# A change to a kernel

A Trainium2 kernel in raw Bass. Each change is traced through the code before it is run; then its result is given, and at the end why.

## The inputs

The reference program's inputs, by name, type and shape:

~~~text
L0_attn_x: float32 [32, 256, 128]
L0_attn_norm_gamma: float32 [128]
L0_attn_norm_beta: float32 [128]
L0_attn_in_w: float32 [128, 768]
L0_attn_in_b: float32 [768]
L0_attn_conv_w: float32 [256, 1, 3]
L0_attn_conv_b: float32 [256]
L0_attn_A_log: float32 [256, 64]
L0_attn_B_p: float32 [256, 64]
L0_attn_C_p: float32 [256, 64]
L0_attn_D_p: float32 [256]
L0_attn_out_w: float32 [256, 128]
L0_attn_out_b: float32 [128]
L0_ffn_gate_w: float32 [16, 128]
L0_ffn_Wg: float32 [16, 256, 128]
L0_ffn_Wu: float32 [16, 256, 128]
L0_ffn_Wd: float32 [16, 128, 256]
L0_ffn_Ws_g: float32 [256, 128]
L0_ffn_Ws_u: float32 [256, 128]
L0_ffn_Ws_d: float32 [128, 256]
L1_attn_qkv_w: float32 [128, 384]
L1_attn_qkv_b: float32 [384]
L1_attn_gate_w: float32 [128, 128]
L1_attn_gate_b: float32 [128]
L1_attn_ln_g: float32 [128]
L1_attn_ln_b: float32 [128]
L1_ffn_gate_w: float32 [128, 8]
L1_ffn_gate_b: float32 [8]
L1_ffn_w1: float32 [8, 128, 512]
L1_ffn_b1: float32 [8, 512]
L1_ffn_w2: float32 [8, 512, 128]
L1_ffn_b2: float32 [8, 128]
L1_ffn_ws1: float32 [128, 512]
L1_ffn_bs1: float32 [512]
L1_ffn_ws2: float32 [512, 128]
L1_ffn_bs2: float32 [128]
L2_attn_W_dq: float32 [128, 32]
L2_attn_W_uq: float32 [32, 128]
L2_attn_W_dkv: float32 [128, 32]
L2_attn_W_uk: float32 [32, 128]
L2_attn_W_uv: float32 [32, 128]
L2_attn_W_o: float32 [128, 128]
L2_ffn_base_W: float32 [128, 128]
L2_ffn_base_b: float32 [128]
L2_ffn_shared_A: float32 [16, 128]
L2_ffn_shared_B: float32 [128, 16]
L2_ffn_routed_A: float32 [6, 16, 128]
L2_ffn_routed_B: float32 [6, 128, 16]
L2_ffn_router_W: float32 [6, 128]
L2_ffn_router_b: float32 [6]
L3_attn_W_in: float32 [128, 128]
L3_attn_b_in: float32 [128]
L3_attn_W_out: float32 [128, 128]
L3_attn_b_out: float32 [128]
L3_attn_decay: float32 []
L3_attn_mix: float32 []
L3_ffn_in_proj_w: float32 [384, 128]
L3_ffn_in_proj_b: float32 [384]
L3_ffn_out_proj_w: float32 [128, 128]
L3_ffn_out_proj_b: float32 [128]
L3_ffn_ln1_g: float32 [128]
L3_ffn_ln1_b: float32 [128]
L3_ffn_ln2_g: float32 [128]
L3_ffn_ln2_b: float32 [128]
L3_ffn_w_group: float32 [128, 4]
L3_ffn_b_group: float32 [4]
L3_ffn_w_expert: float32 [4, 128, 2]
L3_ffn_b_expert: float32 [4, 2]
L3_ffn_w1: float32 [8, 128, 256]
L3_ffn_b1: float32 [8, 256]
L3_ffn_w2: float32 [8, 256, 128]
L3_ffn_b2: float32 [8, 128]
~~~

## The kernel

This version passes the check below. Parts that the changes do not touch are left out, as marked.

~~~python
from contextlib import ExitStack, contextmanager
import concourse.bass as bass
from concourse import mybir
from concourse.alu_op_type import AluOpType as ALU
ACT = mybir.ActivationFunctionType
AX = mybir.AxisListType.X
F32 = mybir.dt.float32
BF16 = mybir.dt.bfloat16
I32 = mybir.dt.int32
ds = bass.ds
P = 128
NB, SEQ, D = 32, 256, 128
TPB = SEQ // P
NT = NB * TPB
UT = 4
U = UT * P
NU = NT // UT
EPS = 1e-5
INNER, NSTATE = 256, 64
CB = INNER // P
# ... lines 21 to 24 left out
NH, HD = 16, 8
# ... lines 26 to 46 left out
OFF, NPACK = {}, 0
# ... lines 48 to 53 left out
        self.semaphores, self.name, self.per, self.held = semaphores, name, per, None
# ... lines 55 to 61 left out
    def now(self, i, k):
        return self.sem, i * self.per + (self.held[1] + k)
# ... lines 64 to 84 left out
class SlotSignal(Signal):
    def __init__(self, semaphores, name, per, u, of):
        super().__init__(semaphores, name, per)
        self.u, self.of = u, of
    def raises(self, steps):
        return self.per * len(range(self.u, steps, self.of))
# ... lines 91 to 113 left out
def build(nc, x_in, pack_in, maskb_in, w0_in, w1_in, w3_in, out, ktab, ychan, q_stack, k_stack, ones_rows, v_ones,
          m_parts, xs1, xs3, ys):
    ctx = ExitStack()
    with ctx:
# ... lines 118 to 122 left out
        def sb(name, shape, dt=F32, stack=ctx):
            return stack.enter_context(nc.sbuf_tensor(name, shape, dt))
        def bank(name, stack, n=1):
            return stack.enter_context(nc.psum_tensor(name, [P, n, 512], F32))
# ... lines 127 to 138 left out
        ident = c("ident")
        loaded = sem("loaded")
# ... lines 141 to 143 left out
        chained = sem("chained")
# ... lines 145 to 159 left out
        def link(dve, ins):
            n_chain[0] += 1
            ins.then_inc(chained, 1)
            dve.wait_ge(chained, n_chain[0])
# ... lines 164 to 207 left out
        for t, nf, choices in (("e1", F1 // P, 2), ("e3", F3 // P, 1)):
            per = NT * choices // (NU // 2)
            moes[t] = (
# ... lines 211 to 213 left out
                ([SlotSignal(pool, f"{t}_row_tiles{g}", 16, 0, 8) for g in range(4)], sig(t + "_weights", 1), sig(t + "_turned", 1),
                 sig(t + "_kept", 1), sig(t + "_tile_hidden", nf), sig(t + "_tile_acted", nf), sig(t + "_tile_out", 1),
                 SlotSignal(pool, t + "_empty", 2, 0, 8), SlotSignal(pool, t + "_keys", 2, 0, 8), sig(t + "_biased", 1), sig(t + "_result", 1)))
# ... lines 217 to 225 left out
        projections = {t: (Front(t, 1), dict(
            {k: sig(f"{t}_{k}", n) for k, n in (("kept", 1), ("pr", 2), ("hi", 2), ("r1", 2),
                                               ("mid", 2), ("lo", 2), ("v", 1), ("vc", 1))},
            stored=[SlotSignal(pool, f"{t}_stored{j}", 96, j, 3) for j in range(3)],
# ... lines 230 to 239 stand in the diff
            @block.sync
            def _(sp):
                sp.dma_start(pack[:, :], pack_in).then_inc(loaded, 16)
                sp.wait_ge(loaded, 16)
# ... lines 244 to 246 left out
        def count(dve, src, first, n, *written):
            dve.wait_ge(*written)
            for t in range(n):
                dve.bn_stats(bn6[:, ds(first + t, 1), :], src[:, ds(first + t, 1), :])
        def stats(src, twice=False):
            with nc.Block() as block:
# ... lines 253 to 280 left out
                def _(act):
                    act.wait_ge(chained, k0 + 8)
                    act.activation(rstd[:, :], tmpa[:, :], ACT.Sqrt).then_inc(acted, 1)
                    if twice:
                        act.wait_ge(chained, k0 + 8 + 5 + 4)
                        act.activation(rstd2[:, :], tmpa[:, :], ACT.Sqrt).then_inc(acted, 1)
        def norm_tiles(dve, done, dst, src, first, n, r, ready_to_write, extra=None):
# ... lines 288 to 293 left out
            ins.then_inc(done.sem, 1)
        def turn_tiles(pe, done, ps, nrm, n, *waits):
# ... lines 296 to 299 left out
            ins.then_inc(done.sem, 1)
        SI, SJ = 8, SEQ // 8
        QUAD = P // 4
        rows_of = ((2, xs1), (1, xs3))
        with ExitStack() as st:
# ... lines 305 to 307 left out
            far = sb("k_far", [P, P, SI], stack=st)
# ... lines 309 to 313 left out
            k_zero = sb("k_zero", [P, CB, P], stack=st)
# ... lines 315 to 320 left out
            with nc.Block() as block:
# ... lines 322 to 354 left out
                def _(pe):
# ... lines 356 to 362 left out
                    half = at_col[:, :, :, :].rearrange("p b (h q) j -> p (b h) (q j)", h=2)
# ... lines 364 to 417 left out
        with ExitStack() as st_u:
# ... lines 419 to 503 left out
            with ExitStack() as st:
                GC = 8
# ... lines 506 to 619 left out
                    def added(n, j, r):
                        dve.wait_ge(*c_biased.now(n, 1))
                        dve.wait_ge(*c_out.now(n, 1))
                        xs = x_res[:, ds(n * UT, UT), :]
                        dve.tensor_tensor(xs, xs, ps_o[:, j, :].rearrange("p (t d) -> p t d", t=UT), ALU.add
                                          ).then_inc(c_x.sem, 1)
                        count(dve, x_res, n * UT, UT, *c_x.now(n, 1))
# ... lines 627 to 680 left out
        def route(tag, src, weights, bias, n_out, logits, h_all=None, affine=None, fetch=None):
# ... lines 682 to 753 left out
        NG = NB // 8
# ... lines 755 to 876 left out
                        def at(i, n):
                            return xe[:, ds(i * (2 * NB * CAP) + n * 512, 512)]
# ... lines 879 to 976 left out
                            def added(n, j, r):
                                dve.wait_ge(*f_o.now(n, 1))
                                xs = x_res[:, ds(n * TPB, TPB), :]
                                dve.tensor_tensor(xs, xs, ps_o[:, 0, 0:SEQ].rearrange("p (t d) -> p t d", t=TPB),
                                                  ALU.add).then_inc(f_x.sem, 1)
                                count(dve, x_res, n * TPB, TPB, *f_x.now(n, 1))
# ... lines 983 to 1104 left out
                    def added(b, j, r):
                        dve.wait_ge(*l_rec.now(b, 1))
                        for t in range(TPB):
                            xs = x_res[:, ds(b * TPB + t, 1), :].rearrange("p o d -> p (o d)")
                            ins = dve.scalar_tensor_tensor(xs, ov[:, t, 0:D], den[:, t:t + 1], xs, ALU.mult, ALU.add)
                        ins.then_inc(l_x.sem, 1)
# ... lines 1111 to 1133 left out
                    def scores(b, j, r):
                        pe.wait_ge(*l_qk.now(b, 1))
                        pe.wait_ge(*l_am.last(b, 1))
                        pe.matmul(ps_a[:, 0, 0:SEQ], qk[j][:, 1, 0:P], qk[j][:, 0, :], start=True, stop=True)
                        pe.matmul(ps_a[:, 0, SEQ:SEQ + P], qk[j][:, 1, P:SEQ], qk[j][:, 0, P:SEQ], start=True, stop=True
                                  ).then_inc(l_a.sem, 1)
                    def weigh(b, j, r):
                        pe.wait_ge(*l_am.now(b, 1))
                        pe.wait_ge(*l_vc.now(b, 1))
                        pe.wait_ge(*l_x.last(b, 1))
                        pe.matmul(ps_o[:, 0, 0:VW], am[j][:, 0:P], v1[j][:, 0, :], start=True, stop=True)
                        pe.matmul(ps_o[:, 0, VW:2 * VW], am[j][:, P:SEQ], v1[j][:, 0, :], start=True, stop=False)
                        pe.matmul(ps_o[:, 0, VW:2 * VW], am[j][:, SEQ:SEQ + P], v1[j][:, 1, :], start=False, stop=True
                                  ).then_inc(l_o.sem, 1)
# ... lines 1148 to 1420 left out
                            def weights(n, j):
                                at = nc.values_load(place[0:1, ds(n, 1)], engines=(mybir.EngineType.DVE,), min_val=0,
                                                    max_val=(n_exp - 1) * wc,
                                                    skip_runtime_bounds_check_because="an expert's number times its width")
                                dve.wait_ge(*e_y.now(n, -3))
                                dve.tensor_scalar(wt[j % 4][:, :], w[:, :, :].rearrange("p e w -> p (e w)")[:, ds(at, wc)],
                                                  1.0, None, ALU.mult).then_inc(e_w.sem, 1)
# ... lines 1428 to 1510 left out
        def collect(tag, choices, acc):
            loads, adds = collects[tag]
            S = len(loads)
            with ExitStack() as st:
                CT = 2 * UT
# ... lines 1516 to 1549 left out
        with ExitStack() as st1:
            h_all = sb("h_all1", [P, NT * P], stack=st1)
            s1, s2 = (sb(f"m1_sel{j}", [P, NT, E1], stack=st1) for j in range(2))
# ... lines 1553 to 1580 left out
        def project(tag, src, w, keep=None):
            fr, s = projections[tag]
            with ExitStack() as st:
# ... lines 1584 to 1593 left out
                with pool.loop_block(NU) as block:
                    k_set = n_chain[0] + S
                    @block.vector
                    def _(dve):
# ... lines 1598 to 1602 left out
                        def split(n, j, r):
                            for m in range(2):
                                dve.wait_ge(*s["hi"].now(n, m + 1))
                                dve.wait_ge(*s["lo"].ago(n, m + 1, S))
                                if w["b"][m] is None:
                                    dve.tensor_tensor(rest[j][:, m, :], ps_qk[:, m, :], parts[j][:, m, 0, :],
                                                      ALU.subtract).then_inc(s["r1"].sem, 1)
# ... lines 1610 to 1613 left out
                        def split_on(n, j, r):
                            for m in range(2):
                                dve.wait_ge(*s["mid"].now(n, m + 1))
                                dve.tensor_tensor(parts[j][:, m, 2, :], rest[j][:, m, :], parts[j][:, m, 1, :],
                                                  ALU.subtract).then_inc(s["lo"].sem, 1)
                            dve.wait_ge(*s["v"].now(n, 1))
                            dve.wait_ge(*s["v_stored"][j].last(r, 16))
                            to, got = v1[j][:, :, :, 0:HD], ps_v[:, 0, :].rearrange("p (t h e) -> p t h e", t=UT, h=NH)
# ... lines 1622 to 1638 left out
                    def _(pe):
                        def turn(n, j, r):
                            turn_tiles(pe, fr.tps, ps_t[:, 0, :], nrm[j], UT, fr.nrm.now(n, 1), fr.hT.last(n, 1))
                        def project(n, j, r):
# ... lines 1643 to 1648 left out
                            for t in range(UT):
                                dst = ps_v[:, 0, t * D:(t + 1) * D]
# ... lines 1651 to 1654 left out
                    def _(act):
                        def turned(n, j, r):
                            act.wait_ge(*fr.tps.now(n, 1))
                            act.wait_ge(*s["v"].ago(n, 1, S))
                            act.activation(hT[j][:, :], ps_t[:, 0, :], ACT.Copy).then_inc(fr.hT.sem, 1)
# ... lines 1660 to 1668 left out
                        def second_part(n, j, r):
                            for m in range(2):
                                act.wait_ge(*s["r1"].now(n, m + 1))
                                act.activation(parts[j][:, m, 1, :], rest[j][:, m, :], ACT.Copy).then_inc(s["mid"].sem, 1)
                        staggered(act, NU, S, (1, first_part), (0, turned), (1, second_part))
                    @block.sync
                    def _(sp):
                        sp.wait_ge(chained, k_set)
                        def store(n, j, r):
                            sp.wait_ge(*s["lo"].now(n, 2))
                            row = 0
                            for i in range(3):
                                to = [d.rearrange("h e a t -> (h e) a t")[:, row:row + 3 - i, ds(n * U, U)]
                                      for d in (q_stack, k_stack)]
                                sp.dma_start(to[0], parts[j][:, 0, 0:3 - i, :]).then_inc(s["stored"][j].sem, 16)
                                sp.dma_start(to[1], parts[j][:, 1, i:i + 1, :].to_broadcast([P, 3 - i, U])
# ... lines 1685 to 1691 left out
                        for j in range(S):
                            last = len(range(j, NU, S)) - 1
                            sp.wait_ge(*s["stored"][j].now(last, PARTS))
# ... lines 1695 to 1730 stand in the diff
                    with eng.Fori(0, (NB - 4) // SLOTS) as i:
                        for v in range(1, SLOTS + 1):
                            step(i * SLOTS + v, v % SLOTS, i + v // SLOTS, first=True, turn=True, body=True, tail=True)
                    for b in range(NB - 3, NB + 1):
                        step(b, b % SLOTS, b // SLOTS, first=b + 2 < NB, turn=b + 1 < NB, body=b < NB, tail=True)
                def ahead(u, r, n):
# ... lines 1737 to 1743 stand in the diff
                            sp.dma_start(msk[:, :], maskb_in).then_inc(loaded, 16)
                        sp.wait_ge(chained, k_zero)
                        for u in range(SLOTS):
                            sp.dma_start(sk[u][KR:KM, :, :], ones_rows).then_inc(ones_in[n_att], 16)
                        def load(b, u):
                            cols = ds(b * SEQ, SEQ)
                            up = s["loaded"][u].sem
                            sp.dma_start(sq[u][0:KR, :, :], q_stack.rearrange("h e a t -> (e a) h t")[:, :, cols]
                                         ).then_inc(up, 16)
                            sp.dma_start(sk[u][0:KR, :, :], k_stack.rearrange("h e a t -> (e a) h t")[:, :, cols]
                                         ).then_inc(up, 16)
                            sp.dma_start(sq[u][KR:KM, :, :], zrow[:, :, :]).then_inc(up, 16)
                            sp.dma_start(vb[u][:, :, :, :].rearrange("p t h e -> p t (h e)"),
                                         v_ones[ds(b * TPB, TPB)].rearrange("t p w -> p t w")).then_inc(up, 16)
                        def step(b, u, r, first, turn, body, tail):
                            if first and tail and not (isinstance(b, int) and b + 3 >= NB):
# ... lines 1760 to 1768 stand in the diff
                            load(b, b)
                        run(sp, step)
                    @block.vector
                    def _(dve):
                        link(dve, dve.memset(zrow[:, :, :], 0.0))
# ... lines 1774 to 1972 stand in the diff
            w_qkv = sb("w_qkv2", [P, 3, D], stack=st2)
            with ExitStack() as st:
                w_turned = sb("w_turned2", [64, D], stack=st)
                ps_w = bank("w_ps2", st, 4)
                with nc.Block() as block:
                    k0, p0 = n_chain[0], n_pe[0]
                    @block.tensor
                    def _(pe):
                        pe_done(pe.transpose(ps_w[0:64, 0, 0:D], c("wlow"), ident))
                        pe.wait_ge(chained, k0 + 1)
                        pe.matmul(ps_w[:, 1, 0:D], w_turned[0:32, :], c("wuq", rows=32), start=True, stop=True)
                        for n, name in ((1, "wuk"), (2, "wuv")):
                            first = OFF[name][0]
# ... lines 1986 to 1998 left out
        with ExitStack() as st2:
# ... lines 2000 to 2003 left out
            with ExitStack() as st:
                s1, s2, ex = (sb(f"m2_sel{j}", [P, NT, E2], stack=st) for j in range(3))
                m1, m2, t1 = (sb(f"m2_t{j}", [P, NT], stack=st) for j in range(3))
                with nc.Block() as block:
# ... lines 2008 to 2023 left out
                    def _(act):
                        act.wait_ge(chained, k0 + 3)
                        act.activation(ex[:, :, :], ex[:, :, :], ACT.Exp).then_inc(acted, 1)
            with ExitStack() as st:
# ... lines 2028 to 2033 left out
                ps_o = bank("m_ps_o", st, S)
                with pool.loop_block(NU) as block:
                    k_set = n_chain[0] + S
                    @block.vector
                    def _(dve):
# ... lines 2039 to 2050 left out
                        def added(n, j, r):
                            xs = x_res[:, ds(n * UT, UT), :]
                            dve.wait_ge(*m_o.now(n, 1))
                            dve.tensor_tensor(xs, xs, ps_o[:, j, :].rearrange("p (t d) -> p t d", t=UT), ALU.add
                                              ).then_inc(m_x.sem, 1)
                            count(dve, x_res, n * UT, UT, *m_x.now(n, 1))
                        staggered(dve, NU, S, (0, combined), (2, added))
                    @block.tensor
                    def _(pe):
# ... lines 2060 to 2067 left out
                        def turn(n, j, r):
# ... lines 2069 to 2094 left out
        with ExitStack() as st:
# ... lines 2096 to 2105 left out
            ps_o = bank("s_ps_o", st, S)
            with pool.loop_block(NU) as block:
                k_set = n_chain[0] + 3 + S
                @block.vector
                def _(dve):
# ... lines 2111 to 2131 left out
                    def added(n, j, r):
                        xs = x_res[:, ds(n * UT, UT), :]
                        dve.wait_ge(*s_biased.now(n, 1))
                        dve.wait_ge(*s_o.now(n, 1))
                        dve.tensor_tensor(xs, xs, ps_o[:, j, :].rearrange("p (t d) -> p t d", t=UT), ALU.add
                                          ).then_inc(s_x.sem, 1)
                        count(dve, x_res, n * UT, UT, *s_x.now(n, 1))
# ... lines 2139 to 2156 left out
                    def project_out(n, j, r):
                        pe.wait_ge(*s_sc.now(n, 2))
                        pe.wait_ge(*s_x.ago(n, 1, S))
                        for t in range(UT):
                            o = ps_o[:, j, t * D:(t + 1) * D]
                            ins = pe.matmul(o, state[j][:, t // TPB, (t % TPB) * P:(t % TPB + 1) * P], c("wout3"),
                                            start=True, stop=True)
                        ins.then_inc(s_o.sem, 1)
# ... lines 2165 to 2270 left out
def kernel(**inputs):
# ... lines 2272 to 2363 left out
    ktab = nc.dram_tensor("ktab", (INNER, P + SEQ), F32).ap()
    ychan = nc.dram_tensor("ychan", (INNER, NB, SEQ), F32).ap()
# ... lines 2366 to 2368 left out
    m_parts = nc.dram_tensor("m_parts", (3, NH, SEQ), BF16).ap()
# ... lines 2370 to 2374 left out
~~~

## The check

Each version is built for the chip and then run in the instruction-level simulator with its race detector on. The run must end, and the outputs must be finite and agree with the reference within bounds. A version can fail by a data race, a semaphore race, a deadlock, NaN or inf, wrong values, a read of memory that it has not written, or a refusal by the build. The simulator fills memory that was never written with NaN and refuses most reads of bytes that still belong to an earlier tile. The race detector takes semaphore waits and drains, with what follows from them, as order. Queue order serves between TensorE's matmuls and transposes, except in the row-tile case below; on another engine it does not order a compute instruction's write after an earlier compute instruction's read, whatever the distance. It also counts as data races, when nothing orders them, two engines on one PSUM bank and 32-partition quadrant, reads included; two matmuls from different row tiles of one tiling mode into one bank and quadrant; and two Pool instructions in which different Q7 cores both read or both write the same 16 partitions, the cores being counted from each operand's start partition. A wait on an engine's compute instruction covers its earlier compute instructions. Most reads of SBUF or PSUM bytes last written under another tensor's name are refused, padding included.

## Change 1, to the kernel above

~~~diff
--- before.py
+++ after.py
@@ -230,10 +230,10 @@
             v_stored=[SlotSignal(pool, f"{t}_v_stored{j}", 16, j, 3) for j in range(3)])) for t in ("p2", "p3")}
         attns = {t: dict(
             {k: sig(f"{t}_{k}", n) for k, n in (
-                ("s1", NH), ("mx", NH), ("nm", 1), ("mt", 1), ("mhi", 1), ("mr", 1), ("mmid", 1), ("mlo", 1), ("mout", 16),
-                ("min", 16), ("s2", NH), ("ex", NH), ("pv", 4), ("ev", 4), ("tu", 4), ("rec", 4), ("on", 4), ("ot", 1),
+                ("s1", units), ("mx", units), ("mf", 1), ("ms", 3), ("ml", 1), ("mt", 1), ("mc", 1), ("mout", 16), ("min", 16),
+                ("vp", 2), ("s2", NH), ("ex", NH), ("pv", 4), ("ev", 2), ("tu", 2), ("rec", 2), ("on", 2), ("ot", 1),
                 ("otc", 1), ("out", 1), ("x", 1))},
-            loaded=[SlotSignal(pool, f"{t}_loaded{u}", 64, u, 4) for u in range(4)]) for t in ("h2", "h3")}
+            loaded=[SlotSignal(pool, f"{t}_loaded{u}", 64, u, 4) for u in range(4)]) for t, units in (("h2", 6), ("h3", 8))}
         z_s, z_n, z_g, z_a = sig("z_shifted", 1), sig("z_normed", 1), sig("z_gain", 1), sig("z_done", 1)
         z_d = [SlotSignal(pool, f"z_stored{j}", 16, j, 6) for j in range(6)]
         with nc.Block() as block:
@@ -1695,36 +1695,46 @@
                             sp.wait_ge(*s["v_stored"][j].now(last, 16))
         HG = 4
         GROUPS = NH // HG
+        BLOCKS = GROUPS // 2
         SLOTS = 4
+        VW = HD + 1
         def attend(tag, causal, dst, w):
             s = attns[tag]
             n_att = list(attns).index(tag)
             scale = HD ** -0.5
-            VW = HD + 1
+            SW = SEQ + P if causal else TPB * SEQ
+            UNITS = s["mx"].per
             def at(name, b, k):
                 return s[name].now(b, k)
+            def head(h):
+                g, j = h // HG, h % HG
+                return 8 * (g // 2) + 2 * j + g % 2
             with ExitStack() as st:
                 sq = [sb(f"{tag}_sq{u}", [P, NH, SEQ], BF16, stack=st) for u in range(SLOTS)]
                 sk = [sb(f"{tag}_sk{u}", [P, NH, SEQ], BF16, stack=st) for u in range(SLOTS)]
                 zrow = sb(f"{tag}_zrow", [KM - KR, NH, SEQ], BF16, stack=st)
                 vb = [sb(f"{tag}_vb{u}", [P, TPB, NH, VW], stack=st) for u in range(SLOTS)]
-                mx = sb(f"{tag}_mx", [P, NH, TPB], stack=st)
-                nm = sb(f"{tag}_nm", [P, TPB, NH], stack=st)
-                mpart = sb(f"{tag}_mpart", [NH, 3, SEQ], BF16, stack=st)
-                mrest = sb(f"{tag}_mrest", [NH, SEQ], stack=st)
-                pt = [sb(f"{tag}_pt{n}", [P, HG, TPB, SEQ], stack=st) for n in range(2)]
-                sums = [sb(f"{tag}_sums{n}", [P, SEQ], stack=st) for n in range(2)]
-                rec = sb(f"{tag}_rec", [P, TPB, HG], stack=st)
+                vp = [sb(f"{tag}_vp{n}", [P, TPB, NH, 32], stack=st) for n in range(2)]
+                nm = [sb(f"{tag}_nm{n}", [P, NH, TPB], stack=st) for n in range(2)]
+                mpart = sb(f"{tag}_mpart", [P, TPB, 3, NH], BF16, stack=st)
+                mrest = sb(f"{tag}_mrest", [P, TPB, NH], stack=st)
+                mT = sb(f"{tag}_mT", [3 * NH, SEQ], BF16, stack=st)
+                pt = [sb(f"{tag}_pt{n}", [P, HG, SW], stack=st) for n in range(2)]
+                sums = [sb(f"{tag}_sums{n}", [P, SEQ], stack=st) for n in range(BLOCKS)]
+                rec = sb(f"{tag}_rec", [P, TPB, 8], stack=st)
                 on = sb(f"{tag}_on", [P, TPB, NH, HD], stack=st)
                 oT = sb(f"{tag}_oT", [P, SEQ], stack=st)
+                identb = sb(f"{tag}_identb", [P, P], BF16, stack=st)
+                zero = sb(f"{tag}_zero", [P, 1], stack=st)
                 if causal:
+                    far = [sb(f"{tag}_far{n}", [P, NH], stack=st) for n in range(2)]
                     msk = sb(f"{tag}_msk", [P, 3 * P], stack=st)
                     mskb = sb(f"{tag}_mskb", [P, 3 * P], BF16, stack=st)
-                ps_1 = bank(f"{tag}_ps_1", st, 2)
-                ps_2 = bank(f"{tag}_ps_2", st, 3)
-                ps_o = bank(f"{tag}_ps_o", st)
-                ps_s = bank(f"{tag}_ps_s", st)
-                ps_m = bank(f"{tag}_ps_m", st)
+                ps_1 = bank(f"{tag}_ps_1", st, 4)
+                ps_2 = bank(f"{tag}_ps_2", st, 2)
+                ps_of = bank(f"{tag}_ps_o", st)
+                ps_mf = bank(f"{tag}_ps_m", st)
+                ps_o, ps_m = ps_of[:, 0, 0:SEQ], ps_mf[:, 0, 0:SEQ]
                 def run(eng, step):
                     for b in range(-2, 1):
                         step(b, b % SLOTS, b // SLOTS, first=True, turn=b >= -1, body=b >= 0, tail=False)
@@ -1737,7 +1747,7 @@
                     return (u + n) % SLOTS, r + (u + n) // SLOTS
                 with pool.loop_block(NB) as block:
                     k_zero = n_chain[0] + 2 * SLOTS + 1
-                    k_set = k_zero + (2 if causal else 1)
+                    k_set = k_zero + (5 if causal else 4)
                     @block.sync
                     def _(sp):
                         if causal:
@@ -1760,9 +1770,9 @@
                                 sp.wait_ge(*at("pv", b, 0))
                                 load(b + 3, ahead(u, r, 3)[0])
                             if turn:
-                                sp.wait_ge(*at("mlo", b + 1, 1))
+                                sp.wait_ge(*at("mc", b + 1, 1))
                                 sp.wait_ge(*at("min", b + 1, 0))
-                                sp.dma_start(m_parts.rearrange("a h t -> h a t"), mpart[:, :, :]).then_inc(s["mout"].sem, 16)
+                                sp.dma_start(m_parts.rearrange("a h t -> (a h) t"), mT[:, :]).then_inc(s["mout"].sem, 16)
                                 sp.wait_ge(*at("mout", b + 1, 16))
                                 sp.dma_start(sq[ahead(u, r, 1)[0]][KR:KM, :, :], m_parts).then_inc(s["min"].sem, 16)
                         for b in range(SLOTS):
@@ -1774,199 +1784,260 @@
                         for u in range(SLOTS):
                             link(dve, dve.memset(sq[u][:, :, :], 0.0))
                             link(dve, dve.memset(sk[u][:, :, :], 0.0))
-                        link(dve, dve.memset(ps_o[:, :, :], 0.0))
+                        for n in range(2):
+                            link(dve, dve.memset(vp[n][:, :, :, :], 0.0))
+                        link(dve, dve.memset(zero[:, :], 0.0))
+                        link(dve, dve.tensor_copy(identb[:, :], ident))
                         if causal:
                             dve.wait_ge(loaded, 32)
                             link(dve, dve.tensor_copy(mskb[:, :], msk[:, :]))
-                        def maximum(b, h):
-                            dve.wait_ge(*at("s1", b, h + 1))
-                            if h == 0:
-                                dve.wait_ge(*at("nm", b, 0))
-                            sv = ps_1[:, h % 2, :].rearrange("p (q k) -> p q k", q=TPB)
-                            if causal:
-                                dve.tensor_reduce(mx[:, h, 0:1], sv[:, 0, 0:P], AX, ALU.max)
-                                dve.tensor_reduce(mx[:, h, 1:2], sv[:, 1, :], AX, ALU.max).then_inc(s["mx"].sem, 1)
+                        def maximum(b, u, k):
+                            n = u % 2
+                            dve.wait_ge(*at("s1", b, k + 1))
+                            if k == 0:
+                                dve.wait_ge(*at("ml", b, -1))
+                            pair = ps_1[:, 2 * (k % 2):2 * (k % 2) + 2, :]
+                            if not causal:
+                                to, got = nm[n][:, 2 * k:2 * k + 2, :], pair.rearrange("p o (q c) -> p o q c", q=TPB)
+                            elif k % 3 < 2:
+                                h0 = 8 * (k // 3) + HG * (k % 3)
+                                to = nm[n][:, h0:h0 + HG, :].rearrange("p h q -> p q h")
+                                got = pair.rearrange("p o (h c) -> p o h c", h=HG)
                             else:
-                                dve.tensor_reduce(mx[:, h, :], sv, AX, ALU.max).then_inc(s["mx"].sem, 1)
-                        def norm(b, g):
-                            tv = ps_s[:, 0, 0:SEQ].rearrange("p (q j e) -> p q j e", q=TPB, j=HG)
-                            dve.wait_ge(*at("tu", b, g + 1))
-                            dve.wait_ge(*at("on", b, g))
+                                to = far[n][:, 8 * (k // 3):8 * (k // 3) + 8].rearrange("p (o h) -> p o h", o=2)
+                                got = pair.rearrange("p o (h c) -> p o h c", h=HG)
+                            dve.tensor_reduce(to, got, AX, ALU.max, negate=True).then_inc(s["mx"].sem, 1)
+                        def norm(b, k):
+                            tv = ps_m.rearrange("p (q h e) -> p q h e", q=TPB, e=16)
+                            dve.wait_ge(*at("tu", b, k + 1))
+                            dve.wait_ge(*at("on", b, k))
                             dve.reciprocal(rec[:, :, :], tv[:, :, :, HD]).then_inc(s["rec"].sem, 1)
-                            dve.wait_ge(*at("rec", b, g + 1))
-                            if g == 0:
+                            dve.wait_ge(*at("rec", b, k + 1))
+                            if k == 0:
                                 dve.wait_ge(*at("ot", b, 0))
-                            dve.tensor_tensor(on[:, :, HG * g:HG * (g + 1), :], tv[:, :, :, 0:HD],
-                                              rec[:, :, :].unsqueeze(3).to_broadcast([P, TPB, HG, HD]), ALU.mult
+                            dve.tensor_tensor(on[:, :, 8 * k:8 * (k + 1), :], tv[:, :, :, 0:HD],
+                                              rec[:, :, :].unsqueeze(3).to_broadcast([P, TPB, 8, HD]), ALU.mult
                                               ).then_inc(s["on"].sem, 1)
+                        def added(b):
+                            dve.wait_ge(*at("out", b, 1))
+                            xd = dst[:, ds(b * TPB, TPB), :]
+                            dve.tensor_tensor(xd, xd, ps_m.rearrange("p (t d) -> p t d", t=TPB), ALU.add
+                                              ).then_inc(s["x"].sem, 1)
                         def step(b, u, r, first, turn, body, tail):
-                            for g in range(GROUPS):
-                                for j in range(HG):
-                                    if j == 2 and g == 1 and turn:
-                                        dve.wait_ge(*at("mhi", b + 1, 1))
-                                        dve.wait_ge(*at("mlo", b + 1, 0))
-                                        dve.tensor_tensor(mrest[:, :], ps_m[0:NH, 0, 0:SEQ], mpart[:, 0, :], ALU.subtract
-                                                          ).then_inc(s["mr"].sem, 1)
-                                    if j == 2 and g == 3 and tail:
-                                        dve.wait_ge(*at("out", b - 1, 1))
-                                        xd = dst[:, ds((b - 1) * TPB, TPB), :]
-                                        dve.tensor_tensor(xd, xd, ps_m[:, 0, 0:SEQ].rearrange("p (t d) -> p t d", t=TPB),
-                                                          ALU.add).then_inc(s["x"].sem, 1)
-                                    if j == 3 and g < 2 and tail:
-                                        norm(b - 1, g + 2)
-                                    if j == 3 and g >= 2 and body:
-                                        norm(b, g - 2)
-                                    if first:
-                                        maximum(b + 2, HG * g + j)
+                            for k in range(UNITS):
+                                if first:
+                                    maximum(b + 2, u, k)
+                                if k == 0 and tail:
+                                    norm(b - 1, 0)
+                                if k == (2 if causal else 3) and tail:
+                                    norm(b - 1, 1)
+                                if k == UNITS - 2 and tail:
+                                    added(b - 1)
+                            if first and causal:
+                                dve.wait_ge(*at("mx", b + 2, UNITS))
+                                dve.tensor_tensor(nm[u % 2][:, :, 1], nm[u % 2][:, :, 1], far[u % 2][:, :], ALU.min
+                                                  ).then_inc(s["mf"].sem, 1)
                             if tail:
                                 count(dve, dst, (b - 1) * TPB, TPB, *at("x", b - 1, 1))
-                            if first:
-                                dve.wait_ge(*at("mx", b + 2, NH))
-                                dve.wait_ge(*at("mt", b + 2, 0))
-                                dve.tensor_scalar(nm[:, :, :].rearrange("p q h -> p h q"), mx[:, :, :], -1.0, None, ALU.mult
-                                                  ).then_inc(s["nm"].sem, 1)
                         run(dve, step)
                     @block.gpsimd
                     def _(gp):
+                        gp.wait_ge(chained, k_set)
+                        def split_max(b, n):
+                            neg, done = nm[n][:, :, :].rearrange("p h q -> p q h"), s["ms"]
+                            none = zero[:, 0:1].unsqueeze(2).to_broadcast([P, TPB, NH])
+                            gp.wait_ge(*(at("mf", b, 1) if causal else at("mx", b, UNITS)))
+                            gp.wait_ge(*at("mt", b, 0))
+                            gp.tensor_tensor(mpart[:, :, 0, :], neg, none, ALU.add).then_inc(done.sem, 1)
+                            gp.wait_ge(*at("ms", b, 1))
+                            gp.tensor_tensor(mrest[:, :, :], neg, mpart[:, :, 0, :], ALU.subtract).then_inc(done.sem, 1)
+                            gp.wait_ge(*at("ms", b, 2))
+                            gp.tensor_tensor(mpart[:, :, 1, :], mrest[:, :, :], none, ALU.add).then_inc(done.sem, 1)
+                            gp.wait_ge(*at("ms", b, 3))
+                            gp.tensor_tensor(mpart[:, :, 2, :], mrest[:, :, :], mpart[:, :, 1, :], ALU.subtract
+                                             ).then_inc(s["ml"].sem, 1)
+                        def spread_values(b, u, r):
+                            n = u % 2
+                            gp.wait_ge(*s["loaded"][u].now(r, 64))
+                            for half in range(2):
+                                heads = slice(half, NH, 2)
+                                gp.tensor_tensor(vp[n][:, :, heads, 16 * half:16 * half + VW], vb[u][:, :, heads, :],
+                                                 zero[:, 0:1].unsqueeze(2).unsqueeze(3).to_broadcast([P, TPB, NH // 2, VW]), ALU.add
+                                                 ).then_inc(s["vp"].sem, 1)
                         def step(b, u, r, first, turn, body, tail):
                             if turn:
-                                gp.wait_ge(*at("mmid", b + 1, 1))
-                                gp.tensor_tensor(mpart[:, 2, :], mrest[:, :], mpart[:, 1, :], ALU.subtract
-                                                 ).then_inc(s["mlo"].sem, 1)
+                                nxt = ahead(u, r, 1)
+                                split_max(b + 1, nxt[0] % 2)
+                                if tail:
+                                    gp.wait_ge(*at("pv", b, 0))
+                                spread_values(b + 1, *nxt)
                         run(gp, step)
                     @block.tensor
                     def _(pe):
                         pe.wait_ge(chained, k_set)
                         pe.wait_ge(ones_in[n_att], 16 * SLOTS)
+                        def unit_free(b, u, r, k):
+                            if k == 0:
+                                pe.wait_ge(*s["loaded"][u].now(r, 64))
+                            pe.wait_ge(*at("mx", b, k - 1))
                         def max_scores(b, u, r, h):
-                            if h == 0:
-                                pe.wait_ge(*s["loaded"][u].now(r, 64))
-                            pe.wait_ge(*at("mx", b, h - 1))
+                            if h % 2 == 0:
+                                unit_free(b, u, r, h // 2)
                             for q in range(TPB):
-                                nk = (q + 1) * P if causal else SEQ
-                                o = ps_1[:, h % 2, q * SEQ:q * SEQ + nk]
-                                ins = pe.matmul(o, sq[u][:, h, q * P:(q + 1) * P], sk[u][:, h, 0:nk],
-                                                start=True, stop=not causal)
-                                if causal:
-                                    ins = pe.matmul(o[:, q * P:nk], mskb[:, 0:P], mskb[:, P:2 * P],
-                                                    start=False, stop=True)
-                            ins.then_inc(s["s1"].sem, 1)
+                                ins = pe.matmul(ps_1[:, h % 4, q * SEQ:(q + 1) * SEQ], sq[u][:, h, q * P:(q + 1) * P],
+                                                sk[u][:, h, :], start=True, stop=True)
+                            if h % 2:
+                                ins.then_inc(s["s1"].sem, 1)
+                        def near_scores(b, u, h, to, q):
+                            o = to[:, (h % HG) * P:(h % HG + 1) * P]
+                            pe.matmul(o, sq[u][:, h, q * P:(q + 1) * P], sk[u][:, h, q * P:(q + 1) * P], start=True, stop=False)
+                            return pe.matmul(o, mskb[:, 0:P], mskb[:, P:2 * P], start=False, stop=True)
+                        def near_heads(b, u, r, half, part, heads, q):
+                            k = 3 * half + part
+                            h0 = 8 * half + HG * part
+                            if heads[0] == 0 and q == 0:
+                                unit_free(b, u, r, k)
+                            for j in heads:
+                                ins = near_scores(b, u, h0 + j, ps_1[:, 2 * (k % 2) + q, :], q)
+                            if heads[-1] == HG - 1 and q == TPB - 1:
+                                ins.then_inc(s["s1"].sem, 1)
+                        def far_heads(b, u, r, half, part):
+                            k = 3 * half + 2
+                            if part == 0:
+                                unit_free(b, u, r, k)
+                            for j in range(HG):
+                                ins = pe.matmul(ps_1[:, 2 * (k % 2) + part, j * P:(j + 1) * P],
+                                                sq[u][:, 8 * half + HG * part + j, P:2 * P],
+                                                sk[u][:, 8 * half + HG * part + j, 0:P], start=True, stop=True)
+                            if part == 1:
+                                ins.then_inc(s["s1"].sem, 1)
+                        def masked_max_scores(b, u, r, h):
+                            half, i = h // 8, h % 8
+                            if i == 0:
+                                near_heads(b, u, r, half, 0, (0, 1, 2, 3), 0)
+                            if i == 1:
+                                near_heads(b, u, r, half, 0, (0, 1, 2, 3), 1)
+                            if i == 2:
+                                near_heads(b, u, r, half, 1, (0, 1), 0)
+                            if i == 3:
+                                near_heads(b, u, r, half, 1, (2, 3), 0)
+                            if i == 4:
+                                near_heads(b, u, r, half, 1, (0, 1, 2, 3), 1)
+                            if i == 5:
+                                far_heads(b, u, r, half, 0)
+                            if i == 7:
+                                far_heads(b, u, r, half, 1)
                         def scores(b, u, h):
                             if h == 0:
                                 pe.wait_ge(*at("min", b, 16))
-                            pe.wait_ge(*at("ex", b, h - 2 if h else 0))
-                            for t in range(TPB):
-                                q0 = t * P if causal else 0
-                                o = ps_2[:, h % 3, t * SEQ:(t + 1) * SEQ]
-                                ins = pe.matmul(o[:, q0:], sk[u][:, h, t * P:(t + 1) * P], sq[u][:, h, q0:],
-                                                start=True, stop=not causal)
-                                if causal:
-                                    ins = pe.matmul(o[:, q0:q0 + P], mskb[:, 0:P], mskb[:, 2 * P:3 * P],
-                                                    start=False, stop=True)
+                            pe.wait_ge(*at("ex", b, h - 1))
+                            o, hd = ps_2[:, h % 2, :], head(h)
+                            if causal:
+                                pe.matmul(o[:, 0:SEQ], sk[u][:, hd, 0:P], sq[u][:, hd, :], start=True, stop=False)
+                                pe.matmul(o[:, 0:P], mskb[:, 0:P], mskb[:, 2 * P:3 * P], start=False, stop=True)
+                                pe.matmul(o[:, SEQ:SW], sk[u][:, hd, P:2 * P], sq[u][:, hd, P:], start=True, stop=False)
+                                ins = pe.matmul(o[:, SEQ:SW], mskb[:, 0:P], mskb[:, 2 * P:3 * P], start=False, stop=True)
+                            else:
+                                for t in range(TPB):
+                                    ins = pe.matmul(o[:, t * SEQ:(t + 1) * SEQ], sk[u][:, hd, t * P:(t + 1) * P], sq[u][:, hd, :],
+                                                    start=True, stop=True)
                             ins.then_inc(s["s2"].sem, 1)
-                        def weigh(b, u, g):
-                            pe.wait_ge(*at("ex", b, HG * (g + 1)))
-                            pe.wait_ge(*at("ev", b, g))
-                            for t in range(TPB):
-                                q0 = t * P if causal else 0
-                                for j in range(HG):
-                                    o = ps_o[32 * j:32 * j + VW, 0, q0:SEQ]
-                                    ins = pe.matmul(o, vb[u][:, t, HG * g + j, :], pt[g % 2][:, j, t, q0:], start=(t == 0),
-                                                    stop=(t == TPB - 1), skip_group_check=True)
-                            ins.then_inc(s["pv"].sem, 1)
-                        def turn_sums(b, g):
-                            pe.wait_ge(*at("ev", b, g + 1))
-                            pe.wait_ge(*at("on", b, g))
+                        def weigh(b, u, g, t):
+                            if t == 0:
+                                pe.wait_ge(*at("ex", b, HG * (g + 1)))
+                                if g % 2 == 0:
+                                    pe.wait_ge(*at("ev", b, g // 2))
+                                if g == 0:
+                                    pe.wait_ge(*at("vp", b, 2))
+                            q0 = t * P if causal else 0
+                            for j in range(HG):
+                                ins = pe.matmul(ps_o[32 * j:32 * (j + 1), q0:], vp[u % 2][:, t, head(HG * g + j), :],
+                                                pt[g % 2][:, j, t * SEQ:(t + 1) * SEQ - q0],
+                                                start=(g % 2 == 0 and t == 0), stop=(g % 2 == 1 and t == TPB - 1),
+                                                skip_group_check=True)
+                            if t == TPB - 1:
+                                ins.then_inc(s["pv"].sem, 1)
+                        def turn_sums(b, k):
+                            pe.wait_ge(*at("ev", b, k + 1))
                             for q in range(TPB):
-                                ins = pe.transpose(ps_s[:, 0, q * P:(q + 1) * P], sums[g % 2][:, q * P:(q + 1) * P], ident)
+                                ins = pe.transpose(ps_m[:, q * P:(q + 1) * P], sums[k][:, q * P:(q + 1) * P], ident)
                             ins.then_inc(s["tu"].sem, 1)
                         def turn_max(b):
-                            pe.wait_ge(*at("nm", b, 1))
-                            pe.wait_ge(*at("x", b, -2))
+                            pe.wait_ge(*at("ml", b, 1))
                             for q in range(TPB):
-                                ins = pe.transpose(ps_m[0:NH, 0, q * P:(q + 1) * P], nm[:, q, :], ident)
+                                ins = pe.matmul(ps_m[0:3 * NH, q * P:(q + 1) * P],
+                                                mpart[:, q, :, :].rearrange("p a h -> p (a h)"), identb[:, :], start=True, stop=True)
                             ins.then_inc(s["mt"].sem, 1)
-                        def turn_out(b, mr_wait):
-                            pe.wait_ge(*at("on", b, GROUPS))
-                            if mr_wait:
-                                pe.wait_ge(*at("mr", b + 2, 1))
-                            pe.wait_ge(*at("x", b, 0))
+                        def turn_out(b):
+                            pe.wait_ge(*at("on", b, BLOCKS))
                             for q in range(TPB):
-                                ins = pe.transpose(ps_m[:, 0, q * P:(q + 1) * P],
+                                ins = pe.transpose(ps_m[:, q * P:(q + 1) * P],
                                                    on[:, q, :, :].rearrange("p h e -> p (h e)"), ident)
                             ins.then_inc(s["ot"].sem, 1)
                         def project_out(b):
                             pe.wait_ge(*at("otc", b, 1))
                             for t in range(TPB):
-                                o = ps_m[:, 0, t * D:(t + 1) * D]
-                                ins = pe.matmul(o, oT[:, t * P:(t + 1) * P], w["o"], start=True, stop=True)
+                                ins = pe.matmul(ps_m[:, t * D:(t + 1) * D], oT[:, t * P:(t + 1) * P], w["o"], start=True, stop=True)
                             ins.then_inc(s["out"].sem, 1)
                         def step(b, u, r, first, turn, body, tail):
                             later = ahead(u, r, 2)
-                            for g in range(GROUPS):
-                                for j in range(HG):
-                                    if body:
-                                        scores(b, u, HG * g + j)
-                                    if j == 1 and g == 2 and tail:
-                                        turn_out(b - 1, turn)
-                                    if j == 0 and g == 3 and tail:
-                                        project_out(b - 1)
-                                    if j == 2:
-                                        if g and body:
-                                            weigh(b, u, g - 1)
-                                        if not g and tail:
-                                            weigh(b - 1, (u - 1) % SLOTS, GROUPS - 1)
-                                    if j == 3:
-                                        if g < 2 and tail:
-                                            turn_sums(b - 1, g + 2)
-                                        if g == 0 and turn:
-                                            turn_max(b + 1)
-                                        if g >= 2 and body:
-                                            turn_sums(b, g - 2)
-                                    if first:
-                                        max_scores(b + 2, *later, HG * g + j)
+                            for h in range(NH):
+                                g, j = h // HG, h % HG
+                                if body:
+                                    scores(b, u, h)
+                                if j in (1, 2):
+                                    if g and body:
+                                        weigh(b, u, g - 1, j - 1)
+                                    if not g and tail:
+                                        weigh(b - 1, (u - 1) % SLOTS, GROUPS - 1, j - 1)
+                                if h == 1 and tail:
+                                    if not (isinstance(b, int) and b < 2):
+                                        pe.wait_ge(*at("x", b - 2, 1))
+                                    turn_sums(b - 1, 0)
+                                if h == 4 and turn:
+                                    if tail:
+                                        pe.wait_ge(*at("on", b - 1, 1))
+                                    elif body:
+                                        pe.wait_ge(*at("mc", b, 1))
+                                    turn_max(b + 1)
+                                if h == 8 and tail:
+                                    pe.wait_ge(*(at("mc", b + 1, 1) if turn else at("on", b - 1, 1)))
+                                    turn_sums(b - 1, 1)
+                                if h == 11 and tail:
+                                    turn_out(b - 1)
+                                if h == 14 and tail:
+                                    project_out(b - 1)
+                                if first:
+                                    (masked_max_scores if causal else max_scores)(b + 2, *later, h)
                         run(pe, step)
                     @block.scalar
                     def _(act):
                         def weights(b, h):
                             g, j = h // HG, h % HG
                             act.wait_ge(*at("s2", b, h + 1))
-                            act.wait_ge(*at("pv", b, g - 1))
-                            sv = ps_2[:, h % 3, :].rearrange("p (t q) -> p t q", t=TPB)
-                            to = pt[g % 2][:, j]
-                            if causal:
-                                act.activation(to[:, 0, :], sv[:, 0, :], ACT.Exp, scale=scale)
-                                act.activation(to[:, 1, P:], sv[:, 1, P:], ACT.Exp, scale=scale).then_inc(s["ex"].sem, 1)
-                            else:
-                                act.activation(to, sv, ACT.Exp, scale=scale).then_inc(s["ex"].sem, 1)
-                        def keep_sums(b, g):
-                            act.wait_ge(*at("pv", b, g + 1))
-                            act.wait_ge(*at("tu", b, g - 1))
-                            act.activation(sums[g % 2][:, :], ps_o[:, 0, 0:SEQ], ACT.Copy
-                                           ).then_inc(s["ev"].sem, 1)
+                            if j == 0:
+                                act.wait_ge(*at("pv", b, g - 1))
+                            act.activation(pt[g % 2][:, j, :], ps_2[:, h % 2, 0:SW], ACT.Exp, scale=scale).then_inc(s["ex"].sem, 1)
+                        def keep_sums(b, k):
+                            act.wait_ge(*at("pv", b, 2 * k + 2))
+                            act.wait_ge(*at("tu", b, k - 1))
+                            act.activation(sums[k][:, :], ps_o, ACT.Copy).then_inc(s["ev"].sem, 1)
                         def step(b, u, r, first, turn, body, tail):
-                            for g in range(GROUPS):
+                            for h in range(NH):
                                 if body:
-                                    for j in range(HG - 1):
-                                        weights(b, HG * g + j)
-                                if g and body:
-                                    keep_sums(b, g - 1)
-                                if not g and tail:
-                                    keep_sums(b - 1, GROUPS - 1)
-                                if body:
-                                    weights(b, HG * g + HG - 1)
-                                if g == 0 and turn:
+                                    weights(b, h)
+                                if h == 3 and tail:
+                                    keep_sums(b - 1, 1)
+                                if h == 4 and turn:
                                     act.wait_ge(*at("mt", b + 1, 1))
                                     act.wait_ge(*at("mout", b + 1, 0))
-                                    act.activation(mpart[:, 0, :], ps_m[0:NH, 0, 0:SEQ], ACT.Copy
-                                                   ).then_inc(s["mhi"].sem, 1)
-                                if g == 1 and turn:
-                                    act.wait_ge(*at("mr", b + 1, 1))
-                                    act.activation(mpart[:, 1, :], mrest[:, :], ACT.Copy).then_inc(s["mmid"].sem, 1)
-                                if g == 2 and tail:
+                                    act.activation(mT[:, :], ps_m[0:3 * NH, :], ACT.Copy).then_inc(s["mc"].sem, 1)
+                                if h == 11 and body:
+                                    keep_sums(b, 0)
+                                if h == 12 and tail:
                                     act.wait_ge(*at("ot", b - 1, 1))
                                     act.wait_ge(*at("out", b - 1, 0))
-                                    act.activation(oT[:, :], ps_m[:, 0, 0:SEQ], ACT.Copy).then_inc(s["otc"].sem, 1)
+                                    act.activation(oT[:, :], ps_m, ACT.Copy).then_inc(s["otc"].sem, 1)
                         run(act, step)
         stats(x_res)
         with ExitStack() as st2:
~~~

### Trace

1. The diff, in order.
 - Signals: `nm, mhi, mr, mmid, mlo` go; `mf, ms(3), ml, mc, vp(2)` come. `s1`/`mx` become 6 (h2) or 8 (h3) per batch, and `ev, tu, rec, on` become 2.
 - Buffers: new `vp`, two `nm`, `mpart` on 128 partitions, `mT` [48, 256], `pt` of width SW, `identb`, `zero`, `far`. PSUM: `ps_1` 4 banks, `ps_2` 2, `ps_o` 1, `ps_m` 1; `ps_s` goes.
 - `k_set` offset is now 5 or 4.
 - SP: waits `mc`, sends `mT`.
 - DVE: `ps_o` memset goes; negated two-bank maxima, `norm` over 8 heads, `added`, `mf`.
 - Pool: splits the maximum, spreads the values.
 - PE: units of two banks, packed scores, 32-wide value matmuls, `ps_m` shared four ways.
 - ACT: one Exp per head, `sums[k]`, copy into `mT`.

2. Space and set-up. Banks: 4 + 2 + 1 + 1 = 8, the eight banks of PSUM. SBUF growth: `vp` is 2 × 2·16·32·4 = 8192 bytes, against smaller `mpart` and `mrest`, and causal `pt` loses 4096. It is small, and the whole total is left out. Links after `k_zero`: two `vp`, `zero`, `identb` = 4, plus `mskb` = 5. This matches `k_set`, for which PE and Pool wait.

3. Is `ps_o` fully written without the memset? `ps_o[32 * j:32 * (j + 1), q0:]` with 32 stationary columns fills four quadrants. The first matmul (g even, t=0) has q0 = 0 and start=True over 256 columns. Later ones add: t=1 causal on 128:256, then g odd. Each start clears only its own quadrant of the bank, as the Trainium skill's PSUM page describes, so the four groups do not disturb one another. `vp` padding is zeroed by memset. Closed.

4. Head order. `head(h)` gives 8(g//2)+2j+g%2. For g=1, j=2 it is 5, an odd head, whose values stand in columns 16:25 of quadrant 2. After the transpose, column 32·2+16 is slot 5 of `"p (q h e)"` with e=16. `norm` writes slots 8k..8k+7 of `on`, the natural order. The denominator is at HD = 8, the ones column. The maximum parts also use natural head numbers, and `scores` uses `hd` for both operands. Closed.

5. Maximum units, causal. Unit 0 gets bank 0 (q=0) at i=0 and bank 1 (q=1) at i=1, with the increment. Unit 1: i=2, 3, then increment at i=4. Unit 2: i=5, then increment at i=7. That is six per batch. `unit_free` for k waits `mx` ≥ k−1, so unit k−2 has been read; for k=0 the value −1 covers unit 4 of the previous batch, which had the same pair. `got` is [P,2,4,128] and `to` [P,2,4]; `far` is eight heads as (2,4). Each near group finishes its mask matmul before the next start in that bank. Non-causal: unit h//2, banks h%4, eight increments. Shapes agree. Which tag is causal stands in left-out lines.

6. `nm` and `far` reuse. `maximum(b+2)` at k=0 waits `ml(b+2, -1)`, that is, batch b is split. Pool had waited `mf(b)`, so DVE's earlier read of `far` is ordered too, although queue order would not do it. `mf` itself waits all six `mx`, since the Trainium skill's Vector page says a same-engine read after a write is unsafe without a wait. min of two negated maxima is the negated larger one. Closed.

7. Pool split. Three `ms` increments, then `ml`. Instructions 2, 3 and 4 wait 1, 2 and 3 in turn. `mpart` is rewritten after `mt(b, 0)`, which followed `ml` of the previous batch, covering `mrest` too. All operands start at partition 0, in SBUF, so cores keep their own rows. Bf16 mixed with fp32 stood on Pool in the removed subtraction as well.

8. `spread_values`: could `vp[n]` be overwritten under a matmul? At step b it writes b+1 after `pv(b, 0)`, when all of b−1 is weighed. At b=−1 and 0 the two buffers are fresh. Could `load(b+3)` overwrite `vb` under Pool's read? SP's `pv(b, 0)` follows weigh(b−1), which waited `vp(b-1, 2)`. Closed. Free dims are 2·8·9, three, as in the DVE `norm` operands.

9. `ps_m` sharing, middle step b=9. h=1: PE waits `x(7)`, writes sums of 8; DVE norm 0 reads. h=4: waits `on(8, 1)`, writes maxima of 10; ACT reads, `mc`. h=8: waits `mc(10, 1)`, writes sums; norm 1 reads. h=11: waits `on(8, 2)`; ACT reads into `oT`. h=14: waits `otc`; DVE adds, `x(8)`.
 First trips: step −1 writes maxima of 0 into an idle bank; step 0 waits `mc(0, 1)`. Step 1 at h=1 has `x(-1, 1)`, which is the held base and passes at once: can PE overwrite maxima of 1 while ACT reads? `turn_sums(0, 0)` waits `ev(0, 1)`, which ACT issues at h=11 of step 0, after its `mc` copy at h=4. The wait covers that copy. Closed.
 Last: b=NB−1 and NB have no turn and wait `on(b-1, 1)` at h=8. Closed.

10. `ps_2`, `pt`, `sums`. `scores` waits `ex(b, h-1)`, so head h−2 has been read. `weights` at j=0 waits `pv(b, g-1)`, freeing group g−2. SW=384 holds 256 columns, then 128; `weigh` at t=1 takes 256:384. `keep_sums(b, k)` waits `tu(b, k-1)` = 2b+k−1, the count after `turn_sums(b-1, k)`. `weigh` for g=2 waits `ev(b, 1)`.

11. Deadlock, causal step b. DVE: max 0 (s1 at PE h=1), norm 0 (tu at h=1), max 1 (h=4), max 2 (h=7), norm 1 (tu at h=8), max 3 (h=9), max 4 (h=12), added (out at h=14), max 5 (h=15). PE at h=4 needs norm 0; at h=8 needs ACT's `mc` and mx 2; at h=11 norm 1; at h=13 mx 4. Each precedes it on DVE. ACT at h=11 needs `pv(b, 2)`, PE h=10; PE h=13 needs `ev(b, 1)`. ACT h=12 needs `ot`, PE h=11; PE h=14 needs `otc`. Non-causal: norm 1 follows max 3 (h=7), `unit_free(5)` at h=10 needs mx 4, and project_out precedes `unit_free(7)`. No cycle. Pool's `pv(b, 0)` is met at PE h=2, after `ml` is already given.

12. The maximum's route to `sq`. PE multiplies 48 columns of `mpart` by the bf16 identity, exact for bf16 values; ACT copies 48 rows to `mT` after `mout(b+1, 0)`. SP writes `m_parts` after the earlier `min`, then waits `mout` fully. The max matmuls that read zero rows of `sq[u]` are done, since `mc` follows every `mx`. Closed.

13. Names and counts. `VW` now binds in `build`; the earlier `l_` block uses a `VW` whose definition is left out, but its indentation matches inline blocks that run before the rebinding. `mf` is neither raised nor waited in the non-causal case; how an unused signal is held is left out. The signal count stays 21.

14. Nothing found breaks order, shape or values. The riskiest new access is the four-way `ps_m` in step 1, closed by `pe.wait_ge(*at("ev", b, k + 1))`. What remains is unseen builder behaviour, such as `negate=True` and stepped slices. A pass is forecast.

Verdict before the run: it passes the check (chance of passing: 82 in 100).

### Result

The version passed the check. It also gave the right result on a Trainium2 chip.

## Why change 1 passed

A near version failed with a data race:

~~~text
PsumBankConflict: PSUM bank conflict (core 0): Activation READ(h2_ps_e) and the earlier PE WRITE(h2_ps_e) both use PSUM bank 7, partitions 0-31, and nothing orders them: the earlier instruction is PE instruction #5125 and engine Activation is only synchronized with PE instructions through #5112.
Prior Instruction I-13610 :  PE Matmult wait:S[signal18]>=586 out=[dt.float32@h2_ps_e_set:[[512, 32], [1, 256]]] in=[dt.float32@h2_pt0_set:[[1536, 128], [1, 256]], dt.float32@h2_vp0_set:[[1024, 128], [1, 32]]] start_tensor_calc=True stop_tensor_calc=False tile_size=(128, 32) tile_position=(0, 0) 
[cut]
~~~

From that version to this one (the hunks that bear on the fault; 5 others are left out):

~~~diff
--- before.py
+++ after.py
@@ -1731,7 +1732,8 @@
                     mskb = sb(f"{tag}_mskb", [P, 3 * P], BF16, stack=st)
                 ps_1 = bank(f"{tag}_ps_1", st, 4)
-                ps_2 = bank(f"{tag}_ps_2", st, 3)
-                ps_e = bank(f"{tag}_ps_e", st)
-                ps_o, ps_m = ps_e[:, 0, 0:SEQ], ps_e[:, 0, SEQ:2 * SEQ]
+                ps_2 = bank(f"{tag}_ps_2", st, 2)
+                ps_of = bank(f"{tag}_ps_o", st)
+                ps_mf = bank(f"{tag}_ps_m", st)
+                ps_o, ps_m = ps_of[:, 0, 0:SEQ], ps_mf[:, 0, 0:SEQ]
                 def run(eng, step):
                     for b in range(-2, 1):
@@ -1926,6 +1931,6 @@
                             if h == 0:
                                 pe.wait_ge(*at("min", b, 16))
-                            pe.wait_ge(*at("ex", b, h - 2))
-                            o, hd = ps_2[:, h % 3, :], head(h)
+                            pe.wait_ge(*at("ex", b, h - 1))
+                            o, hd = ps_2[:, h % 2, :], head(h)
                             if causal:
                                 pe.matmul(o[:, 0:SEQ], sk[u][:, hd, 0:P], sq[u][:, hd, :], start=True, stop=False)
@@ -2013,5 +2018,5 @@
                             if j == 0:
                                 act.wait_ge(*at("pv", b, g - 1))
-                            act.activation(pt[g % 2][:, j, :], ps_2[:, h % 3, 0:SW], ACT.Exp, scale=scale).then_inc(s["ex"].sem, 1)
+                            act.activation(pt[g % 2][:, j, :], ps_2[:, h % 2, 0:SW], ACT.Exp, scale=scale).then_inc(s["ex"].sem, 1)
                         def keep_sums(b, k):
                             act.wait_ge(*at("pv", b, 2 * k + 2))
~~~

The easiest place to break was PSUM traffic while ACT reads a `ps_m` result. At h=4 PE issues `turn_max(b + 1)`. ACT answers with `act.activation(mT[:, :], ps_m[0:3 * NH, :], ACT.Copy)`. At h=5 PE starts `weigh(b, u, 0, 0)`, whose `ex`, `ev` and `vp` waits do not cover that copy. The pair at h=12 and h=13 is alike: ACT's copy into `oT`, then `weigh` for g=2.

Nothing orders these pairs here either. They are safe because `ps_of` and `ps_mf` are separate banks.

The near version put both in `ps_e`, columns 0:256 and 256:512. Its message names an ACT read and an unordered PE write, `start=True`, from `h2_pt0` on partitions 0-31, so j=0 of an even group. Both pairs fit: in each, that write comes 13 PE instructions after the last one ACT has waited for (8 mask and score matmuls, 4 of `scores`, 1), as 5125 is to 5112. The message does not name the read, but the pair at h=4 and h=5 is met first, in step 0, before any copy into `oT`, so it is the one reported.

The rule, from the checker and the Trainium skill's PSUM page, is that two engines may not touch one bank and quadrant at once, even at disjoint columns. The bank was paid for by cutting `ps_2` from 3 to 2, with the wait tightened to `ex(b, h - 1)`.

The trace in hindsight. The forecast was right. Steps 9 and 10 decided most of it: the hand-offs of `ps_m`, and `ps_2` under `at("ex", b, h - 1)`. Step 2 counted 4 + 2 + 1 + 1 = 8 banks but did not say why `ps_o` and `ps_m` need one each, and no step set ACT's `ps_m` reads against `weigh`; that risk was left open, though the count holds. Step 14 ranked sharing inside `ps_m` highest and missed this neighbour. Steps 2, 5 and 13 leaned on left-out lines for the SBUF total, the causal tag and the unused `mf`. The pass settles that the build takes `negate=True`, the stepped slices and the idle signal, and that space suffices.

To carry over. When PSUM tensors are regrouped into banks, list every engine's access by bank and quadrant, and for each read by one engine look at what another engine writes next in that bank, disjoint columns included.
